# A change to a kernel

A Trainium2 kernel in raw Bass. Each change is traced through the code before it is run; then its result is given, and at the end why.

## The inputs

The reference program's inputs, by name, type and shape:

~~~text
x: float32 [128, 64, 1024]
itok_B_8_3872: int32 [128]
L0_cond_log_dt: float32 [64]
L0_cond_C: float32 [64, 64, 2]
L0_cond_log_A_real: float32 [64, 64]
L0_cond_A_imag: float32 [64, 64]
L0_cond_D: float32 [64]
L0_ffn_route_w: float32 [8, 1024]
L0_ffn_A: float32 [8, 16, 1024]
L0_ffn_Bw: float32 [8, 1024, 16]
~~~

## The kernel

This version passes the check below. Parts that the changes do not touch are left out, as marked.

~~~python
import concourse.bass as bass
import numpy as np
from concourse import mybir
from contextlib import ExitStack
F32 = mybir.dt.float32
F32R = mybir.dt.float32r
I32 = mybir.dt.int32
ALU = mybir.AluOpType
ACT = mybir.ActivationFunctionType
AX = mybir.AxisListType
P = 128
ROUND = 12582912.0
TURN = 6.283185
def conv_ffn_kernel(nc, x, lens, log_dt, Cw, log_A_real, A_imag, D, route_w, Aw, Bw, out):
    B, H, L = x.shape
    N = A_imag.shape[1]
    E, R, _ = Aw.shape
    ER = E * R
    NB = L // P
    NE = NB // 2
    Q = 2 * P
    NS = NE - 1
    NW = ER + E
    HALF = L // 2
    G16 = 16
    assert B == P and 2 * N == P and ER == P and HALF == 512 and H % 8 == 0
    ctx = ExitStack()
    with ctx:
        def sb(name, shape, dt=F32):
            return ctx.enter_context(nc.sbuf_tensor(name, shape, dt))
        def bank(name):
            return ctx.enter_context(nc.psum_tensor(name, [P, 512], F32))
        def sem(name):
            return ctx.enter_context(nc.semaphore(name))
# ... lines 35 to 55 left out
        V, VH, VL, RHO = range(4)
# ... lines 57 to 61 left out
        RHO_PARTS = [(0, H // 8), (H // 8, 3 * H // 8), (H // 2, H // 2)]
# ... lines 63 to 82 left out
        CA = sb("CA", [H, 2, N])
# ... lines 84 to 117 left out
        Y = sb("Y", [P, 2, NE, P])
# ... lines 119 to 126 left out
        kdram = nc.dram_tensor("kdram", [2, P + Q], F32, kind="Internal").ap()
# ... lines 128 to 130 left out
        psZ = bank("psZ")
# ... lines 132 to 134 left out
        def psK(h):
            return psX[h.n][0:2, 0:P] if h.n < 2 else psZ[0:2, 384:384 + P]
# ... lines 137 to 173 left out
        frac1_done = sem("frac1_done")
        frac2_done = sem("frac2_done")
        frac_done = sem("frac_done")
        wave_done = sem("wave_done")
        wave1_done = sem("wave1_done")
        grev_done = sem("grev_done")
        ghi_done = sem("ghi_done")
        glo_done = sem("glo_done")
        mx_done = sem("mx_done")
        b_mm = sem("b_mm")
        kcol_done = sem("kcol_done")
        k_turned = sem("k_turned")
        krow_done = sem("krow_done")
        bhi_done = sem("bhi_done")
        blo_done = sem("blo_done")
        thi_done = sem("thi_done")
        tlo_done = sem("tlo_done")
        xt_done = sem("xt_done")
        xhi_done = sem("xhi_done")
        xeven_done = sem("xeven_done")
        xlo_even = sem("xlo_even")
        xlo_odd = sem("xlo_odd")
        s_mm = sem("s_mm")
        s0_copied = sem("s0_copied")
        brought_done = sem("brought_done")
        s_carried = sem("s_carried")
        shi_done = sem("shi_done")
        slo_done = sem("slo_done")
        y_mm = sem("y_mm")
        y_masked = sem("y_masked")
        z_mm = sem("z_mm")
        top_done = sem("top_done")
        rank_done = sem("rank_done")
        best_done = sem("best_done")
        gate_done = sem("gate_done")
        wh_done = sem("wh_done")
        wh_turned = sem("wh_turned")
        whi_done = sem("whi_done")
        wlo_done = sem("wlo_done")
        up_mm = sem("up_mm")
        added = sem("added")
        block = ctx.enter_context(nc.Block())
        class Head:
            def __init__(self, n):
                self.n = n
                self.half = n // 2
                self.quarter = n // 4
                self.s2 = n % 2
                self.s4 = n % 4
                self.there = 0 <= n < H
        def is_head(h, *numbers):
            return h.n in numbers
        def exponents(eng, start, n):
            heads = slice(start, start + n)
            eng.tensor_tensor(rho16[:, heads, :],
                              tab1[:, RHO, heads].rearrange("p (h a) -> p h a", a=1).to_broadcast([P, n, G16]),
                              grid16[:, :].rearrange("p (a g) -> p a g", a=1).to_broadcast([P, n, G16]),
                              ALU.mult).then_inc(rho_done, 1)
        def need(eng, s, count):
            if count > 0:
                eng.wait_ge(s, count)
        def run_steps(step):
            for i in range(H + 1):
                step(lambda d, i=i: Head(i + d))
        def col(t, h):
            return t[:, h.n:h.n + 1]
        def eo(t, j):
            return t[:, j, :]
        @block.sync
        def _(sp):
            sp.dma_start(logs[:, 0:N], log_A_real).then_inc(in_logs, 16)
            sp.dma_start(A_im[:, :], A_imag).then_inc(in_par, 16)
            sp.dma_start(C_nat[:, :, :], Cw).then_inc(in_par, 16)
            def head_rows(t, h):
                return bass.AP(t.tensor, h.n * L, [[H * L, P], [1, L]])
            def load_x(h):
                need(sp, added, (h.n - 3) * 2)
                sp.dma_start(xt[h.s4][:, :], head_rows(x, h)).then_inc(x_in[h.s4], 16)
            def write_kernel(h):
                need(sp, krow_done, h.n + 1)
                need(sp, t_in[h.s2], h.half * 16)
                sp.dma_start(bass.AP(kdram.tensor, h.s2 * (P + Q), [[P, 2], [1, P]]),
                             krow[h.s2][:, :]).then_inc(k_out[h.s2], 16)
            def skew_kernel(h):
                need(sp, thi_done, h.n - 1)
                need(sp, tlo_done, h.n - 1)
                need(sp, k_out[h.s2], h.half * 16 + 16)
                sp.dma_start(Traw[h.s2][:, :],
                             bass.AP(kdram.tensor, h.s2 * (P + Q), [[1, P], [1, Q]])
                             ).then_inc(t_in[h.s2], 16)
            def store_half(h, j):
                need(sp, added, h.n * 2 + j + 1)
                half = slice(j * 512, (j + 1) * 512)
                sp.dma_start(bass.AP(out.tensor, h.n * L + j * 512, [[H * L, P], [1, 512]]),
                             ost[h.s2][:, half]).then_inc(o_out[h.s2], 16)
            def step(head):
                if head(2).there:
                    load_x(head(2))
                    write_kernel(head(2))
                    skew_kernel(head(2))
            load_x(Head(0))
            sp.dma_start(A_nat[:, :], Aw.rearrange("e r d -> (e r) d")).then_inc(in_A, 16)
            sp.dma_start(route_nat[:, :], route_w).then_inc(in_rw, 16)
            sp.wait_ge(zero_row, 2)
            sp.dma_start(Dcol[P - 1:P, :], D.rearrange("(a h) -> a h", a=1)).then_inc(in_D, 16)
            for s in range(2):
                sp.dma_start(kdram[s:s + 1, Q:Q + P], zeros[:, :]).then_inc(pad_done, 16)
            with nc.allow_non_contiguous_dma(reason="expert rows of 16"):
                for e in range(E):
                    sp.dma_start(B_nat[:, :, e * R:(e + 1) * R],
                                 Bw[e].rearrange("(j p) r -> p j r", p=P)).then_inc(in_B, 16)
            sp.dma_start(lens_i[:, :], lens.partition_broadcast(P)).then_inc(in_len, 16)
            load_x(Head(1))
            sp.wait_ge(pad_done, 32)
            for n in range(2):
                write_kernel(Head(n))
                skew_kernel(Head(n))
            run_steps(step)
            for j in range(2):
                store_half(Head(H - 1), j)
            for s in range(2):
                sp.wait_ge(o_out[s], 16 * (H // 2 + s))
                sp.wait_ge(k_out[s], 16 * (H // 2))
                sp.wait_ge(t_in[s], 16 * (H // 2))
        @block.gpsimd
        def _(pool):
# ... lines 300 to 324 left out
            def over(t):
                return t.rearrange("h (a n) -> h a n", a=1).to_broadcast([H, 2, N])
            pool.wait_ge(in_par, 32)
            pool.tensor_tensor(sq[:, 1, :], Ai, Ai, ALU.mult).then_inc(g_set, 1)
            pool.tensor_tensor(cprod[:, 1, :, :], C_parts, over(Ai), ALU.mult).then_inc(g_set, 1)
            pool.wait_ge(exps_set, 1)
            pool.tensor_tensor(sq[:, 0, :], ar, ar, ALU.mult).then_inc(g_set, 1)
            pool.wait_ge(g_set, 3)
            pool.tensor_tensor(den[:, :], sq[:, 0, :], sq[:, 1, :], ALU.add).then_inc(den_set, 1)
            pool.tensor_tensor(cprod[:, 0, :, :], C_parts, over(ar), ALU.mult).then_inc(g_set, 1)
            pool.wait_ge(g_set, 4)
            pool.tensor_tensor(Craw[:, 0, :], cprod[:, 0, 0, :], cprod[:, 1, 1, :], ALU.subtract).then_inc(g_set, 1)
            pool.tensor_tensor(Craw[:, 1, :], cprod[:, 0, 1, :], cprod[:, 1, 0, :], ALU.add).then_inc(g_set, 1)
            pool.wait_ge(g_set, 6)
            pool.wait_ge(tab_done, 1)
            exponents(pool, *RHO_PARTS[1])
            pool.wait_ge(rden_set, 2)
            pool.tensor_tensor(CA[:, :, :], Craw[:, :, :], over(rden[:, :]), ALU.mult).then_inc(ca_set, 1)
            exponents(pool, *RHO_PARTS[2])
            def turn_parts(h):
                need(pool, whole_done, h.n + 1)
                need(pool, frac2_done, h.n - 1)
                pool.tensor_tensor(frac1[h.s2][:, :], whole[h.s2][:, :], turns_h[h.s2][:, :],
                                   ALU.subtract).then_inc(frac1_done, 1)
            def g_table(h):
                need(pool, wave_done, h.n + 1)
                need(pool, grev_done, h.n)
                pool.tensor_tensor(
                    wave1[:, :].rearrange("p (a b) -> p a b", b=G16),
                    wave[h.s2][:, :].rearrange("p (a b) -> p a b", b=G16),
                    magP[:, h.n:h.n + 1, :].rearrange("p a (b c) -> p (a b) c", c=1)
                    .to_broadcast([P, G16, G16]), ALU.mult).then_inc(wave1_done, 1)
                need(pool, wave1_done, h.n + 1)
                need(pool, b_mm, h.n - 1)
                need(pool, ghi_done, h.n - 1)
                need(pool, glo_done, h.n - 1)
                pool.tensor_tensor(
                    Grev[h.s2][:, :].rearrange("p (a b) -> p a b", b=G16),
                    wave1[:, :].rearrange("p (a b) -> p a b", b=G16),
                    magQ[:, h.n:h.n + 1, :].to_broadcast([P, G16, G16]),
                    ALU.mult).then_inc(grev_done, 1)
            def g_lo(h):
                need(pool, ghi_done, h.n + 1)
                need(pool, y_mm, (h.n - 3) * 2)
                pool.tensor_tensor(Glo[h.s4][:, :], Grev[h.s2][:, ::-1], Ghi[h.s4][:, :].bitcast(F32),
                                   ALU.subtract).then_inc(glo_done, 1)
            def t_lo(h):
                need(pool, thi_done, h.n + 1)
                need(pool, y_mm, (h.n - 1) * 2)
                pool.tensor_tensor(Tlo[h.s2][:, :, :].rearrange("p a b -> p (a b)"), Traw[h.s2][:, ::-1],
                                   Thi[h.s2][:, :, :].rearrange("p a b -> p (a b)").bitcast(F32),
                                   ALU.subtract).then_inc(tlo_done, 1)
            def x_lo(h):
                need(pool, xeven_done, h.n + 1)
                need(pool, y_mm, (h.n - 1) * 2)
                pool.tensor_tensor(Xlo[h.s2][:, 0, :], xeven[:, :], Xhi[h.s2][:, 0, :].bitcast(F32),
                                   ALU.subtract).then_inc(xlo_even, 1)
            def s_lo(h):
                need(pool, shi_done, h.n + 1)
                need(pool, y_mm, (h.n - 1) * 2)
                pool.tensor_tensor(Slo[h.s2][:, :], Sf[h.s2][:, :], Shi[h.s2][:, :].bitcast(F32),
                                   ALU.subtract).then_inc(slo_done, 1)
            def step(head):
                if head(0).there and not is_head(head(0), 0):
                    s_lo(head(0))
                if head(1).there:
                    x_lo(head(1))
                if head(3).there:
                    g_table(head(3))
                if head(1).there:
                    t_lo(head(1))
                if head(3).there:
                    g_lo(head(3))
                if head(4).there:
                    turn_parts(head(4))
            first = [Head(n) for n in range(4)]
            turn_parts(first[0])
            x_lo(first[0])
            pool.wait_ge(mag_done, 2)
            g_table(first[0])
            turn_parts(first[1])
            g_table(first[1])
            g_lo(first[0])
            turn_parts(first[2])
            g_lo(first[1])
            t_lo(first[0])
            g_table(first[2])
            s_lo(first[0])
            turn_parts(first[3])
            g_lo(first[2])
            run_steps(step)
        @block.scalar
        def _(act):
            with nc.allow_non_contiguous_dma(reason="64 numbers"):
                act.dma_start(logs[:, N:N + 1], log_dt.rearrange("(h a) -> h a", a=1)).then_inc(in_logs, 16)
            act.wait_ge(cols_set, 2)
            act.activation(warm[:, :], quarter[:, :], ACT.Sin)
            def turns(h):
                need(act, frac1_done, h.n - 1)
                need(act, whole_done, h.n - 1)
                act.activation(turns_h[h.s2][:, :], egrid[:, :], ACT.Identity,
                               scale=col(tab1[:, VH, :], h), bias=quarter[:, :]).then_inc(turns_done, 1)
                act.activation(turns_t[h.s2][:, :], egrid[:, :], ACT.Identity,
                               scale=col(tab1[:, V, :], h), bias=quarter[:, :]).then_inc(turns_done, 1)
            def sines(h):
                need(act, frac_done, h.n + 1)
                need(act, wave1_done, h.n - 1)
                act.activation(wave[h.s2][:, :], fraction[h.s2][:, :], ACT.Sin, scale=TURN).then_inc(wave_done, 1)
            def g_hi(h):
                need(act, grev_done, h.n + 1)
                need(act, y_mm, (h.n - 3) * 2)
                act.activation(Ghi[h.s4][:, :], Grev[h.s2][:, ::-1], ACT.Copy).then_inc(ghi_done, 1)
            def m_matrix(h):
                need(act, b_mm, h.n - 1)
                for j, table in enumerate((M0, M1)):
                    act.activation(Mx[h.s2][:, j * N:(j + 1) * N], twin[:, j * N:(j + 1) * N], ACT.Copy,
                                   scale=col(tab2[:, table, :], h)).then_inc(mx_done, 1)
                act.activation(Mx[h.s2][:, P:P + 1], col(tab2[:, CK, :], h), ACT.Copy).then_inc(mx_done, 1)
            def b_hi(h):
                need(act, b_mm, h.n + 1)
                need(act, k_turned, h.n - 1)
                act.activation(kcol[h.s2][:, 0:1], psB[:, 0, P:P + 1], ACT.Copy).then_inc(kcol_done, 1)
                act.activation(kcol[h.s2][:, 1:2], psB[:, 1, P:P + 1], ACT.Identity,
                               bias=Dcol[:, h.n:h.n + 1]).then_inc(kcol_done, 1)
                need(act, s_mm, h.n - 1)
                act.activation(Bhi[h.s2][:, :, :], psB[:, :, 0:P], ACT.Copy).then_inc(bhi_done, 1)
            def k_row(h):
                need(act, k_turned, h.n + 1)
                need(act, wh_turned, h.n - 2)
                need(act, k_out[h.s2], h.half * 16)
                act.activation(krow[h.s2][:, :], psK(h), ACT.Copy).then_inc(krow_done, 1)
            def t_hi(h):
                need(act, t_in[h.s2], h.half * 16 + 16)
                need(act, y_mm, (h.n - 1) * 2)
                act.activation(Thi[h.s2][:, :, :].rearrange("p a b -> p (a b)"), Traw[h.s2][:, ::-1],
                               ACT.Copy).then_inc(thi_done, 1)
            def x_hi(h, j):
                need(act, xt_done, h.n * 2 + j + 1)
                need(act, y_mm, (h.n - 1) * 2)
                act.activation(eo(Xhi[h.s2], j), psX[j][:, :], ACT.Copy).then_inc(xhi_done, 1)
            def x_even(h):
                need(act, xlo_even, h.n)
                act.activation(xeven[:, :], psX[0][:, :], ACT.Copy).then_inc(xeven_done, 1)
            def store(h):
                need(act, added, h.n * 2 + 2)
                act.dma_start(bass.AP(out.tensor, h.n * L, [[H * L, P], [1, L]]),
                              ost[h.s2][:, :]).then_inc(o_out[h.s2], 16)
            def first_state(h):
                need(act, s_mm, h.n + 1)
                need(act, shi_done, h.n - 1)
                need(act, slo_done, h.n - 1)
                act.activation(Sf[h.s2][:, 0:P], psS[:, 0:P], ACT.Copy).then_inc(s0_copied, 1)
            def s_hi(h):
                need(act, s_carried, h.n * 2 + 2)
                need(act, y_mm, (h.n - 1) * 2)
                act.activation(Shi[h.s2][:, :], Sf[h.s2][:, :], ACT.Copy).then_inc(shi_done, 1)
            def w_hi(h):
                need(act, wh_turned, h.n + 1)
                need(act, up_mm, (h.n - 1) * 2)
                act.activation(whi[h.s2][:, :], psWh, ACT.Copy).then_inc(whi_done, 1)
            def step(head):
                if head(0).there and not is_head(head(0), 0):
                    first_state(head(0))
                if head(4).there:
                    turns(head(4))
                if head(3).there:
                    m_matrix(head(3))
                if head(-2).there:
                    store(head(-2))
                if head(1).there and not is_head(head(0), 0):
                    x_hi(head(1), 0)
                    x_hi(head(1), 1)
                if head(0).there and not is_head(head(0), 0):
                    s_hi(head(0))
                if head(1).there and not is_head(head(0), 0):
                    x_even(head(1))
                if head(2).there:
                    b_hi(head(2))
                if head(3).there:
                    sines(head(3))
                if head(2).there:
                    k_row(head(2))
                if head(1).there:
                    t_hi(head(1))
                if head(-1).there:
                    w_hi(head(-1))
                if head(3).there:
                    g_hi(head(3))
            first = [Head(n) for n in range(4)]
            x_hi(first[0], 0)
            x_hi(first[0], 1)
            x_even(first[0])
            act.wait_ge(tabs_turned, 1)
            act.activation(tab1[:, :, :], psY[0][:, 0:4 * H].rearrange("p (t h) -> p t h", h=H),
                           ACT.Copy).then_inc(tab_done, 1)
            act.wait_ge(phases_done, 1)
            act.activation(sine[:, :, :], phase[:, :, :], ACT.Sin, scale=TURN).then_inc(sines_done, 1)
            act.activation(sine_half[:, :, :], phase[:, :, :], ACT.Sin, scale=TURN / 2).then_inc(sines_done, 1)
            act.wait_ge(consts, 10)
            act.wait_ge(tab_done, 1)
            turns(first[0])
            act.wait_ge(rho_done, 3)
            act.activation(magP[:, :, :], rho16[:, :, :], ACT.Exp, scale=float(G16)).then_inc(mag_done, 1)
            act.activation(magQ[:, :, :], rho16[:, :, :], ACT.Exp).then_inc(mag_done, 1)
            sines(first[0])
            act.wait_ge(tabs_turned, 2)
            act.activation(tab2[:, :, :], psY[1][:, 0:5 * H].rearrange("p (t h) -> p t h", h=H),
                           ACT.Copy).then_inc(tab_done, 1)
            act.wait_ge(tab_done, 2)
            m_matrix(first[0])
            turns(first[1])
            m_matrix(first[1])
            act.wait_ge(in_D, 16)
            b_hi(first[0])
            k_row(first[0])
            sines(first[1])
            turns(first[2])
            g_hi(first[0])
            b_hi(first[1])
            k_row(first[1])
            g_hi(first[1])
            for j in range(2):
                act.wait_ge(b_turned, j + 1)
                act.activation(Bw_hi[:, j * 512:(j + 1) * 512], psY[j][:, :],
                               ACT.Copy).then_inc(bhi_set, 1)
            t_hi(first[0])
            first_state(first[0])
            sines(first[2])
            m_matrix(first[2])
            x_hi(first[1], 0)
            x_hi(first[1], 1)
            x_even(first[1])
            turns(first[3])
            s_hi(first[0])
            g_hi(first[2])
            run_steps(step)
        @block.vector
        def _(dve):
            count = [0]
            def link(ins, but=0):
                count[0] += 1
                ins.then_inc(v_set, 1)
                dve.wait_ge(v_set, count[0] - but)
            TS, TT, STT = dve.tensor_scalar, dve.tensor_tensor, dve.scalar_tensor_tensor
            LOG2E, LN2_HI, LN2_LO = 1.4426950408889634, 0.693359375, -2.12194440e-4
            TAYLOR = (1 / 720, 1 / 120, 1 / 24, 1 / 6, 0.5, 1.0)
            def horner(p, r, c):
                return STT(p, p, c, r, ALU.add, ALU.mult)
# ... lines 573 to 649 left out
            def over(t):
                return t.rearrange("h (a n) -> h a n", a=1).to_broadcast([H, 2, N])
            def whole_turns(h):
                need(dve, turns_done, h.n * 2 + 2)
                need(dve, frac1_done, h.n - 1)
                dve.tensor_scalar(whole[h.s2][:, :], turns_t[h.s2][:, :], ROUND, ROUND,
                                  ALU.add, ALU.subtract).then_inc(whole_done, 1)
            def fractions(h):
                need(dve, frac1_done, h.n + 1)
                need(dve, frac_done, h.n)
                dve.scalar_tensor_tensor(frac2[:, :], egrid[:, :], col(tab1[:, VL, :], h), frac1[h.s2][:, :],
                                         ALU.mult, ALU.add).then_inc(frac2_done, 1)
            def clamp(h):
                need(dve, frac2_done, h.n + 1)
                need(dve, wave_done, h.n - 1)
                dve.tensor_scalar(fraction[h.s2][:, :], frac2[:, :], -0.5, 0.5,
                                  ALU.max, ALU.min).then_inc(frac_done, 1)
            def x_lo(h):
                need(dve, xhi_done, h.n * 2 + 2)
                need(dve, y_mm, (h.n - 1) * 2)
                dve.tensor_tensor(eo(Xlo[h.s2], 1), psX[1][:, :], eo(Xhi[h.s2], 1).bitcast(F32),
                                  ALU.subtract).then_inc(xlo_odd, 1)
            def largest(h):
                need(dve, z_mm, h.n + 1)
                need(dve, gate_done, h.n)
                dve.reduce_max(top[:, :], psZ[:, 0:E], axis=AX.X).then_inc(top_done, 1)
            def first_largest(h):
                need(dve, top_done, h.n + 1)
                dve.scalar_tensor_tensor(rank[:, :], psZ[:, 0:E], top[:, :], desc[:, :],
                                         ALU.is_equal, ALU.mult).then_inc(rank_done, 1)
            def first_best(h):
                need(dve, rank_done, h.n + 1)
                dve.reduce_max(best[:, :], rank[:, :], axis=AX.X).then_inc(best_done, 1)
            def gates(h):
                need(dve, best_done, h.n + 1)
                need(dve, wh_done, h.n)
                dve.tensor_scalar(gate[:, :], rank[:, :], best[:, :], top[:, :],
                                  ALU.is_equal, ALU.mult).then_inc(gate_done, 1)
            def gated(h):
                need(dve, gate_done, h.n + 1)
                need(dve, wh_turned, h.n)
                dve.tensor_tensor(wh[:, :].rearrange("p (e r) -> p e r", r=R),
                                  psZ[:, E:NW].rearrange("p (e r) -> p e r", r=R),
                                  gate[:, :].rearrange("p (e a) -> p e a", a=1)
                                  .to_broadcast([P, E, R]), ALU.mult).then_inc(wh_done, 1)
            def carry(h):
                need(dve, s0_copied, h.n + 1)
                for j in range(NS - 1):
                    need(dve, s_carried, h.n * 2 + j)
                    old, new = slice(j * P, (j + 1) * P), slice((j + 1) * P, (j + 2) * P)
                    for to, fr in ((slice(0, N), slice(N, P)), (slice(N, P), slice(0, N))):
                        dve.scalar_tensor_tensor(brought[to, :], Sf[h.s2][fr, old],
                                                 tab2[fr, BR, h.n:h.n + 1], psS[to, new],
                                                 ALU.mult, ALU.add).then_inc(brought_done, 1)
                    need(dve, brought_done, h.n * 4 + j * 2 + 2)
                    dve.scalar_tensor_tensor(Sf[h.s2][:, new], Sf[h.s2][:, old], col(tab2[:, LR, :], h),
                                             brought[:, :], ALU.mult, ALU.add).then_inc(s_carried, 1)
            def b_lo(h):
                need(dve, bhi_done, h.n + 1)
                need(dve, s_mm, h.n - 1)
                dve.tensor_tensor(Blo[h.s2][:, :, :], psB[:, :, 0:P], Bhi[h.s2][:, :, :].bitcast(F32),
                                  ALU.subtract).then_inc(blo_done, 1)
            def w_lo(h):
                need(dve, whi_done, h.n + 1)
                need(dve, up_mm, (h.n - 1) * 2)
                dve.tensor_tensor(wlo[h.s2][:, :], psWh, whi[h.s2][:, :].bitcast(F32),
                                  ALU.subtract).then_inc(wlo_done, 1)
            def cut(h, j):
                need(dve, y_mm, h.n * 2 + j + 1)
                need(dve, z_mm, h.n)
                dve.tensor_tensor(Y[:, j, :, :].rearrange("p a b -> p (a b)"), psY[j][:, :],
                                  mask[:, j, :, :].rearrange("p a b -> p (a b)"),
                                  ALU.mult).then_inc(y_masked, 1)
            def add(h, j):
                need(dve, up_mm, h.n * 2 + j + 1)
                need(dve, x_in[h.s4], h.quarter * 16 + 16)
                need(dve, o_out[h.s2], h.half * 16)
                half = slice(j * 512, (j + 1) * 512)
                dve.tensor_tensor(ost[h.s2][:, half], psO[j][:, :], xt[h.s4][:, half],
                                  ALU.add).then_inc(added, 1)
            def step(head):
                if head(0).there:
                    carry(head(0))
                if is_head(head(0), 0):
                    whole_turns(head(3))
                    x_lo(head(1))
                if head(-1).there:
                    largest(head(-1))
                if head(3).there:
                    fractions(head(3))
                if head(-1).there:
                    first_largest(head(-1))
                if head(3).there:
                    clamp(head(3))
                if head(-1).there:
                    first_best(head(-1))
                    gates(head(-1))
                    gated(head(-1))
                if head(1).there and not is_head(head(0), 0):
                    x_lo(head(1))
                if head(2).there:
                    b_lo(head(2))
                if head(-1).there:
                    w_lo(head(-1))
                if head(4).there:
                    whole_turns(head(4))
                if head(0).there:
                    cut(head(0), 0)
                    cut(head(0), 1)
                if head(-1).there:
                    add(head(-1), 0)
                    add(head(-1), 1)
            first = [Head(n) for n in range(4)]
            dve.wait_ge(v_set, count[0])
            dve.wait_ge(sines_done, 2)
            link(TT(Lm1[:, 1, :], e1, sine[:, 0, :], ALU.mult), 1)
            link(STT(cm1[:, :, :], sine_half[:, :, :], -2.0, sine_half[:, :, :], ALU.mult, ALU.mult), 1)
            link(TT(pack2[:, BR, 0, :], sine[:, 1, :], e256, ALU.mult), 1)
            link(TT(em1[:, :], e1, cm1[:, 0, :], ALU.mult), 1)
            link(STT(pack2[:, LR, 0, :], cm1[:, 1, :], 1.0, e256, ALU.add, ALU.mult), 1)
            link(STT(Lm1[:, 0, :], e1, -1.0, em1[:, :], ALU.add, ALU.add), 1)
            whole_turns(first[0])
            dve.wait_ge(ca_set, 1)
            link(TT(prod[:, 1, :, :], CA[:, :, :], over(Lm1[:, 1, :]), ALU.mult), 1)
            link(TS(Lre[:, :], Lm1[:, 0, :], 1.0, None, ALU.add), 1)
            link(TT(prod[:, 0, :, :], CA[:, :, :], over(Lm1[:, 0, :]), ALU.mult))
            link(TT(pack2[:, CK, 0, :], prod[:, 0, 0, :], prod[:, 1, 1, :], ALU.subtract), 1)
            link(TT(pack2[:, CK, 1, :], prod[:, 0, 1, :], prod[:, 1, 0, :], ALU.add))
            link(dve.tensor_copy(pack2[:, LR, 1, :], pack2[:, LR, 0, :]), 1)
            link(TS(pack2[:, BR, 1, :], pack2[:, BR, 0, :], -1.0, None, ALU.mult), 1)
            fractions(first[0])
            link(TT(prod[:, 0, :, :], pack2[:, CK, :, :], over(Lre[:, :]), ALU.mult), 1)
            link(TT(prod[:, 1, :, :], pack2[:, CK, :, :], over(Lm1[:, 1, :]), ALU.mult))
            clamp(first[0])
            link(TT(pack2[:, M0, 0, :], prod[:, 0, 0, :], prod[:, 1, 1, :], ALU.subtract), 1)
            link(TT(pack2[:, M1, 0, :], prod[:, 0, 1, :], prod[:, 1, 0, :], ALU.add))
            dve.tensor_copy(pack2[:, M0, 1, :], pack2[:, M1, 0, :]).then_inc(pack2_done, 1)
            TS(pack2[:, M1, 1, :], pack2[:, M0, 0, :], -1.0, None, ALU.mult).then_inc(pack2_done, 1)
            whole_turns(first[1])
            x_lo(first[0])
            fractions(first[1])
            clamp(first[1])
            dve.wait_ge(w_turned, 1)
            dve.tensor_copy(Wt[:, 0:4, E:NW], psZ[:, :].rearrange("p (c w) -> p c w", w=P)).then_inc(w_done, 1)
            dve.tensor_copy(Wt[:, 4:8, E:NW], psO[1][:, :].rearrange("p (c w) -> p c w", w=P)).then_inc(w_done, 1)
            dve.tensor_copy(Wt[:, :, 0:E], psS[:, 0:NB * E].rearrange("p (c w) -> p c w", w=E)).then_inc(w_done, 1)
            b_lo(first[0])
            whole_turns(first[2])
            dve.wait_ge(in_len, 16)
            link(dve.tensor_copy(lens_f[:, :], lens_i[:, :]))
            for c in range(NB):
                TS(mask[:, c % 2, c // 2, :], lens_f[:, :], posn[:, c:c + 1], None,
                   ALU.is_gt).then_inc(mask_done, 1)
            b_lo(first[1])
            fractions(first[2])
            clamp(first[2])
            for j in range(2):
                dve.wait_ge(bhi_set, j + 1)
                TT(Bw_lo[:, j * 512:(j + 1) * 512], psY[j][:, :],
                   Bw_hi[:, j * 512:(j + 1) * 512].bitcast(F32), ALU.subtract).then_inc(blo_set, 1)
            dve.wait_ge(mask_done, NB)
            dve.wait_ge(tab_done, 2)
            run_steps(step)
        @block.tensor
        def _(pe):
            def three(dst, pairs, first, last):
                n = 3 * len(pairs)
                i = 0
                for (ah, al), (bh, bl) in pairs:
                    for a, b in ((ah, bh), (ah, bl), (al, bh)):
                        mm = pe.matmul(dst, a, b, start=first and i == 0, stop=last and i == n - 1,
                                       skip_group_check=True)
                        i += 1
                return mm
            def turn_x(h, j):
                need(pe, x_in[h.s4], h.quarter * 16 + 16)
                need(pe, *((xlo_odd, h.n) if j else (xeven_done, h.n)))
                if is_head(h, 1):
                    pe.wait_ge(krow_done, j + 1)
                for c in range(NE):
                    at = (2 * c + j) * P
                    last = pe.transpose(psX[j][:, c * P:(c + 1) * P], xt[h.s4][:, at:at + P], ident[:, :])
                last.then_inc(xt_done, 1)
            def project(h, j):
                need(pe, y_masked, h.n * 2 + j + 1)
                if j == 0:
                    need(pe, wlo_done, h.n)
                    need(pe, krow_done, min(h.n + 3, H))
                for c in range(NE):
                    last = pe.matmul(psZ[:, 0:NW], Y[:, j, c, :], Wt[:, 2 * c + j, :],
                                     start=(j == 0 and c == 0), stop=(j == 1 and c == NE - 1),
                                     skip_group_check=True)
                if j == 1:
                    last.then_inc(z_mm, 1)
            def bring(h):
                need(pe, xhi_done, h.n * 2 + 2)
                need(pe, xlo_even, h.n + 1)
                need(pe, xlo_odd, h.n + 1)
                need(pe, bhi_done, h.n + 1)
                need(pe, blo_done, h.n + 1)
                need(pe, s_carried, h.n * 2)
                w = NS * P
                three(psS[:, 0:w],
                      [((Bhi[h.s2][:, j, :], Blo[h.s2][:, j, :]), (Xhi[h.s2][:, j, 0:w], Xlo[h.s2][:, j, 0:w]))
                       for j in range(2)], True, True).then_inc(s_mm, 1)
            def inputs(h):
                need(pe, added, (h.n - 3) * 2 - 1)
                need(pe, blo_done, h.n)
                need(pe, mx_done, h.n * 3 + 3)
                need(pe, grev_done, h.n + 1)
                for j in range(2):
                    last = pe.matmul(psB[:, j, :], Grev[h.s2][:, j * P:(j + 1) * P],
                                     Mx[h.s2][:, :], start=True, stop=True, skip_group_check=True)
                last.then_inc(b_mm, 1)
            def turn_k(h):
                need(pe, kcol_done, h.n * 2 + 2)
                need(pe, krow_done, h.n)
                if h.n < 2:
                    need(pe, *((xlo_odd, 1) if h.n else (xeven_done, 1)))
                need(pe, wh_done, h.n - 2)
                need(pe, wlo_done, h.n - 3)
                pe.transpose(psK(h), kcol[h.s2][:, :], ident[:, :]).then_inc(k_turned, 1)
            def within(h, j):
                need(pe, thi_done, h.n + 1)
                need(pe, tlo_done, h.n + 1)
                T = [(Thi[h.s2][:, j, :], Tlo[h.s2][:, j, :]) for j in range(2)]
                X = [(Xhi[h.s2][:, j, :], Xlo[h.s2][:, j, :]) for j in range(2)]
                if is_head(h, 0):
                    pe.wait_ge(blo_set, j + 1)
                need(pe, y_masked, h.n * 2 - 1 + j)
                three(psY[j][:, :], [(T[0], X[j])] + [(T[1], X[0])] * j, True, False)
            def from_states(h):
                need(pe, shi_done, h.n + 1)
                need(pe, slo_done, h.n + 1)
                need(pe, glo_done, h.n + 1)
                for j in range(2):
                    G = tuple(g[h.s4][:, j * P:(j + 1) * P] for g in (Ghi, Glo))
                    three(psY[j][:, P:512], [(G, (Shi[h.s2][:, :], Slo[h.s2][:, :]))],
                          False, True).then_inc(y_mm, 1)
            def turn_wh(h):
                need(pe, wh_done, h.n + 1)
                need(pe, wlo_done, h.n)
                pe.transpose(psWh, wh[:, :], ident[:, :]).then_inc(wh_turned, 1)
            def up(h, ahead):
                need(pe, whi_done, h.n + 1)
                need(pe, wlo_done, h.n + 1)
                if ahead.there:
                    need(pe, blo_done, ahead.n + 1)
                for j in range(2):
                    need(pe, added, h.n * 2 - 1 + j)
                    half = slice(j * 512, (j + 1) * 512)
                    three(psO[j][:, :], [((whi[h.s2][:, :], wlo[h.s2][:, :]),
                                          (Bw_hi[:, half], Bw_lo[:, half]))],
                          True, True).then_inc(up_mm, 1)
            def step(head):
                if head(0).there:
                    bring(head(0))
                if head(-1).there:
                    project(head(-1), 0)
                    project(head(-1), 1)
                if head(1).there:
                    turn_x(head(1), 0)
                    turn_x(head(1), 1)
                if head(2).there and not is_head(head(0), 0):
                    inputs(head(2))
                if head(0).there:
                    within(head(0), 0)
                    within(head(0), 1)
                if is_head(head(0), 0):
                    inputs(head(2))
                if head(2).there:
                    turn_k(head(2))
                if head(-1).there:
                    turn_wh(head(-1))
                if head(0).there:
                    from_states(head(0))
                if head(-1).there:
                    up(head(-1), head(2))
            def turn_tables(pack, bank_, n):
                for t in range(n):
                    last = pe.transpose(bank_[:, t * H:(t + 1) * H],
                                        pack[:, t, :, :].rearrange("h a n -> h (a n)"), ident[0:H, 0:H])
                last.then_inc(tabs_turned, 1)
            first = [Head(n) for n in range(2)]
            pe.wait_ge(consts, 10)
            turn_x(first[0], 0)
            turn_x(first[0], 1)
            pe.wait_ge(pack1_done, 1)
            turn_tables(pack1, psY[0], 4)
            pe.wait_ge(in_A, 16)
            pe.wait_ge(in_rw, 16)
            for c in range(NB):
                cols = slice((c % 4) * P, (c % 4 + 1) * P)
                pe.transpose((psO[1] if c // 4 else psZ)[:, cols], A_nat[:, c * P:(c + 1) * P], ident[:, :])
            for c in range(NB):
                last = pe.transpose(psS[:, c * E:(c + 1) * E], route_nat[:, c * P:(c + 1) * P],
                                    ident[0:E, 0:E])
            last.then_inc(w_turned, 1)
            pe.wait_ge(pack2_done, 2)
            turn_tables(pack2, psY[1], 5)
            inputs(first[0])
            turn_k(first[0])
            pe.wait_ge(in_B, 16 * E)
            for c in range(NB):
                cols = slice((c % 4) * P, (c % 4 + 1) * P)
                if c % 4 == 0:
                    pe.wait_ge(tab_done, c // 4 + 1)
                last = pe.transpose(psY[c // 4][:, cols], B_nat[:, c, :], ident[:, :])
                if c % 4 == 3:
                    last.then_inc(b_turned, 1)
            inputs(first[1])
            turn_k(first[1])
            pe.wait_ge(w_done, 3)
            run_steps(step)
_INS = ['x', 'itok_B_8_3872', 'L0_cond_log_dt', 'L0_cond_C', 'L0_cond_log_A_real', 'L0_cond_A_imag',
        'L0_cond_D', 'L0_ffn_route_w', 'L0_ffn_A', 'L0_ffn_Bw']
def kernel(**inputs):
    import numpy as _np
    import concourse.bacc as _bacc
    from concourse import mybir as _mybir
    from concourse.bass_utils import run_bass_kernel_spmd as _run
    nc = _bacc.Bacc("TRN2", target_bir_lowering=False, num_devices=1)
    arrays, args = {}, []
    for name in _INS:
        a = _np.ascontiguousarray(inputs[name])
        arrays[f"in_{name}_dram"] = a
        args.append(nc.dram_tensor(f"in_{name}_dram", a.shape, _mybir.dt.from_np(a.dtype), kind="ExternalInput").ap())
    shape = inputs['x'].shape
    args.append(nc.dram_tensor("out_0_dram", shape, _mybir.dt.float32, kind="ExternalOutput").ap())
    conv_ffn_kernel(nc, *args)
    r = _run(nc, [arrays], core_ids=[0])
    return r.results[0]["out_0_dram"]
~~~

## The check

Each version is built for the chip and then run in the instruction-level simulator with its race detector on. The run must end, and the outputs must be finite and agree with the reference within bounds. A version can fail by a data race, a semaphore race, a deadlock, NaN or inf, wrong values, a read of memory that it has not written, or a refusal by the build. The simulator fills memory that was never written with NaN and refuses most reads of bytes that still belong to an earlier tile. The race detector takes semaphore waits and drains, with what follows from them, as order. Queue order serves between TensorE's matmuls and transposes, except in the row-tile case below; on another engine it does not order a compute instruction's write after an earlier compute instruction's read, whatever the distance. It also counts as data races, when nothing orders them, two engines on one PSUM bank and 32-partition quadrant, reads included; two matmuls from different row tiles of one tiling mode into one bank and quadrant; and two Pool instructions in which different Q7 cores both read or both write the same 16 partitions, the cores being counted from each operand's start partition. A wait on an engine's compute instruction covers its earlier compute instructions. Most reads of SBUF or PSUM bytes last written under another tensor's name are refused, padding included.

## Change 1, to the kernel above

~~~diff
--- before.py
+++ after.py
@@ -233,7 +233,7 @@
             if count > 0:
                 eng.wait_ge(s, count)
         def run_steps(step):
-            for i in range(H + 1):
+            for i in range(H + 2):
                 step(lambda d, i=i: Head(i + d))
         def col(t, h):
             return t[:, h.n:h.n + 1]
@@ -385,6 +385,8 @@
                 pool.tensor_tensor(Slo[h.s2][:, :], Sf[h.s2][:, :], Shi[h.s2][:, :].bitcast(F32),
                                    ALU.subtract).then_inc(slo_done, 1)
             def step(head):
+                if head(3).there and not is_head(head(0), 0):
+                    turn_parts(head(3))
                 if head(0).there and not is_head(head(0), 0):
                     s_lo(head(0))
                 if head(1).there:
@@ -395,8 +397,6 @@
                     t_lo(head(1))
                 if head(3).there:
                     g_lo(head(3))
-                if head(4).there:
-                    turn_parts(head(4))
             first = [Head(n) for n in range(4)]
             turn_parts(first[0])
             x_lo(first[0])
@@ -489,25 +489,24 @@
                     turns(head(4))
                 if head(3).there:
                     m_matrix(head(3))
-                if head(-2).there:
-                    store(head(-2))
+                if head(-3).there:
+                    store(head(-3))
+                if head(0).there and not is_head(head(0), 0):
+                    s_hi(head(0))
                 if head(1).there and not is_head(head(0), 0):
                     x_hi(head(1), 0)
                     x_hi(head(1), 1)
-                if head(0).there and not is_head(head(0), 0):
-                    s_hi(head(0))
-                if head(1).there and not is_head(head(0), 0):
                     x_even(head(1))
                 if head(2).there:
                     b_hi(head(2))
                 if head(3).there:
                     sines(head(3))
+                if head(-1).there:
+                    w_hi(head(-1))
                 if head(2).there:
                     k_row(head(2))
                 if head(1).there:
                     t_hi(head(1))
-                if head(-1).there:
-                    w_hi(head(-1))
                 if head(3).there:
                     g_hi(head(3))
             first = [Head(n) for n in range(4)]
@@ -728,11 +727,16 @@
                 dve.tensor_tensor(ost[h.s2][:, half], psO[j][:, :], xt[h.s4][:, half],
                                   ALU.add).then_inc(added, 1)
             def step(head):
+                if head(3).there and not is_head(head(0), 0):
+                    whole_turns(head(3))
                 if head(0).there:
                     carry(head(0))
                 if is_head(head(0), 0):
                     whole_turns(head(3))
                     x_lo(head(1))
+                if head(-2).there:
+                    add(head(-2), 0)
+                    add(head(-2), 1)
                 if head(-1).there:
                     largest(head(-1))
                 if head(3).there:
@@ -751,14 +755,9 @@
                     b_lo(head(2))
                 if head(-1).there:
                     w_lo(head(-1))
-                if head(4).there:
-                    whole_turns(head(4))
                 if head(0).there:
                     cut(head(0), 0)
                     cut(head(0), 1)
-                if head(-1).there:
-                    add(head(-1), 0)
-                    add(head(-1), 1)
             first = [Head(n) for n in range(4)]
             dve.wait_ge(v_set, count[0])
             dve.wait_ge(sines_done, 2)
@@ -904,6 +903,8 @@
             def step(head):
                 if head(0).there:
                     bring(head(0))
+                if head(-2).there:
+                    up(head(-2), head(1))
                 if head(-1).there:
                     project(head(-1), 0)
                     project(head(-1), 1)
@@ -923,8 +924,6 @@
                     turn_wh(head(-1))
                 if head(0).there:
                     from_states(head(0))
-                if head(-1).there:
-                    up(head(-1), head(2))
             def turn_tables(pack, bank_, n):
                 for t in range(n):
                     last = pe.transpose(bank_[:, t * H:(t + 1) * H],
~~~

### Trace

1. The hunks, in order.
- `run_steps`: one more step, i = 0..H+1, on all five engines.
- Pool `step`: `turn_parts` moves from the end (head 4) to the start of the next step (head 3, skipped at i = 0). Touches `whole_done`, `frac1_done`, `frac2_done`, `frac1`.
- ACT `step`: `store` goes from head −2 to −3 (`added`, `o_out`, `ost`). `s_hi` moves before `x_hi`. `w_hi` moves before `k_row` and `t_hi` (`psWh`, `psK`, `whi_done`, `krow_done`).
- DVE `step`: `whole_turns` moves to the start of the next step. `add` goes from head −1 at the end to head −2 after `carry` (`psO`, `xt`, `ost`, `added`).
- PE `step`: `up(head(-1), head(2))` at the end becomes `up(head(-2), head(1))` after `bring` (`psO`, `up_mm`, `blo_done`).

2. Is each head still served once per function? DVE: prologue `whole_turns` 0, 1, 2; step 0 does head 3 through `is_head`; step i ≥ 1 does i+3. Pool: prologue `turn_parts` 0..3; step 1 does 4; step H−4 does H−1. `up(i−2)` and `add(i−2)` run for i = 2..H+1, heads 0..H−1. `store(i−3)` runs for i = 3..H+1, heads 0..H−2, and SP's `store_half` does H−1. The closing waits `16 * (H // 2 + s)` see H/2 stores on slot 0 and H/2 − 1 + 2 on slot 1. The counts match.

3. Does the turns chain close a cycle? DVE step i opens with `whole_turns(i+3)`, which needs `turns_done` 2(i+3)+2. ACT's `turns(i+3)` is in step i−1 and needs `frac1_done` and `whole_done` at i+2, heads up to i+1, from step i−2. Pool step i opens with `turn_parts(i+3)`, which needs `whole_done` i+4 from that first DVE instruction, and `frac2_done` i+2, from DVE step i−2. At i = 1: `turns(4)` in ACT step 0, `whole_turns(4)`, `turn_parts(4)`, then `fractions(4)` later in DVE step 1. Every wait points backwards.

4. Does the late `add` block anything? PE step 2: `bring(2)`, then `up(0, 3)`, which needs `whi_done` 1, `wlo_done` 1 and `blo_done` 4. All come from step 1. DVE step 2: `carry(2)` needs `first_state(2)`, the first ACT instruction of step 2, which needs `bring(2)`. Then `add(0, 0)` needs `up_mm` 1. `inputs(4)`, later in PE step 2, has `need(pe, added, (h.n - 3) * 2 - 1)` = 1, met by `add(0, 0)`. SP `load_x(4)` needs `added` 2; `turn_x(4)` is only in PE step 3. `add(i−2)` needs `o_out` at `h.half * 16`, the store of head i−4, issued in ACT step i−1 after `add(i−4)` of step i−2. Last trip: `up(H−1)` has no head ahead, and `add(H−1)` needs the store of H−3 from step H. No stall here.

5. Are `psO`, `psB`, `ost` and `xt` still guarded? The definition of `psB` is left out. On PE the order up(n), inputs(n+4), up(n+1) is kept; only `bring` changed sides of `up`, and it writes `psS`. `up` waits `blo_done` at `ahead.n + 1` with ahead = h+3, the same offset as before, and `added` at `h.n * 2 - 1 + j` for the earlier read of `psO[j]`. `ost[s2]` is rewritten only after `need(dve, o_out[h.s2], h.half * 16)`. `xt[s4]` is reloaded only after `need(sp, added, (h.n - 3) * 2)`, both adds of head h−4. These are explicit waits and hold in the new order.

6. `s_hi(i)` before `x_hi(i+1)`: `s_hi` needs `s_carried` 2i+2 from `carry(i)`, which stands before DVE's `x_lo(i+1)` and needs nothing from `x_hi(i+1)`. It touches SBUF only. `x_even(i+1)` reads `psX[0]` and DVE's `x_lo` reads `psX[1]`, another bank. Closed.

7. `w_hi(i−1)` before `k_row(i+2)`: a cycle? `w_hi` needs `wh_turned` i. PE reaches `turn_wh(i−1)` after `turn_k(i+2)`, which needs `kcol_done` from `b_hi(i+2)` (earlier on ACT), `krow_done` i+2 (`k_row(i+1)`, step i−1) and `wh_done` i (`gated(i−1)`, DVE step i, needing only `project(i−1)`). So `w_hi` can start, and `k_row` follows.

8. Where does `psWh` lie? Its definition is left out. The printed lines tie it to `psZ`:
- `bank` allocates `[P, 512]` fp32, one full bank. `psX[0..1]`, `psY[0..1]`, `psO[0..1]`, `psZ` and `psS` are eight, and the Trainium skill, PSUM — Partial Sum Buffer, gives eight banks. `psWh` must be a view of one of them.
- `k_row` reads `psK(h)` = `psZ[0:2, 384:384 + P]` and waits `need(act, wh_turned, h.n - 2)`. That transpose writes only `psWh`; `k_row` shares no data with it.
- `project` writes only `psZ` and waits `need(pe, wlo_done, h.n)`, the last reader of `psWh`.
- `turn_k` writes `psK` and waits `wlo_done` at `h.n - 3`.
All three waits serve only to keep engines apart on one bank, so `psWh` is read as part of `psZ`, over all 128 partitions.

9. What ordered ACT's `k_row(i+2)` against DVE's `w_lo(i−1)` before? `w_lo` has `need(dve, whi_done, h.n + 1)`. In the old order `k_row(i+2)` came before `w_hi(i−1)` on ACT, and a wait on an engine's compute instruction covers its earlier compute instructions. That was the only link.

10. Is there a link now? Take i = 1. ACT runs `w_hi(0)`, raising `whi_done` to 1, then `k_row(3)`, which reads `psZ` because 3 ≥ 2.
- `k_row(3)` waits `k_turned` 4, `wh_turned` 1 and `k_out[1]` 16. `turn_k(3)` waited `wlo_done` 0, which is no wait. `turn_wh(0)` waited `wlo_done` 0. `k_out[1]` 16 is the prologue's `write_kernel(1)`. `w_hi(0)` waited `up_mm` −2, no wait. Nothing puts it after `w_lo(0)`.
- `w_lo(0)` waits `whi_done` 1. The DVE instructions before it wait at most on `bhi_done` 4 and `xhi_done` 6, both raised before `k_row(3)`. Nothing puts it after `k_row(3)`.
So ACT reads partitions 0..1 of the bank while DVE reads partitions 0..127 of it; both touch quadrant 0. The Trainium skill, PSUM — Partial Sum Buffer, states that a ScalarE read with a VectorE read on one bank and quadrant collides even at disjoint columns, and the check counts it as a data race. Both instructions are released by the same `w_hi`. The gap repeats for i = 1..H−3.

11. Remaining neighbours on `psZ`. `w_hi(i−1)` follows `gated(i−1)` through `wh_done` and `wh_turned`. `project(i)` waits both `krow_done` i+3 and `wlo_done` i, so the next write is safe. No buffer, operand or semaphore is added, so the build has nothing new to refuse.

12. Weighing. Counts, termination and the SBUF buffers hold. One fault remains: `k_row(3)` and `w_lo(0)` in step 1 have no order on any schedule. It rests on `psWh` sharing the bank of `psZ`, which the bank count and three printed waits support. The forecast is a PSUM bank conflict reported as a data race in step 1.

Verdict before the run: it fails with a data race (chance of passing: 6 in 100).

### Result

The version failed with a data race.

~~~text
PsumBankConflict: PSUM bank conflict (core 0): DVE READ(psZ) and the earlier Activation READ(psZ) both use PSUM bank 5, partitions 0-31, and nothing orders them: the earlier instruction is Activation instruction #78 and engine DVE is only synchronized with Activation instructions through #77.
Prior Instruction I-2288 : ACT Activation wait:S[k_out1]>=16 out=[dt.float32@krow1_set:[[128, 2], [1, 128]]] in=[dt.float32@psZ_set+384:[[512, 2], [1, 128]], 0, 1, 0] func=ActivationFunctionType.Copy  update:S[krow_done]++1
Current Instruction I-5409 : DVE TensorTensor wait:S[whi_done]>=1 out=[dt.float32r@wlo0_set:[[128, 128], [1, 128]]] in=[dt.float32@psZ_set+256:[[512, 128], [1, 128]], dt.float32@whi0_set:[[128, 128], [1, 128]]] op=AluOpType.subtract  update:S[wlo_done]++1
~~~

## Trying a fix

Step 10 found it: the `psZ_set+384` read updating `krow_done` is `k_row(3)`, Activation #78; the `psZ_set+256` read updating `wlo_done` is `w_lo(0)`, synchronized only through #77, `w_hi(0)`. `k_row` must wait for `w_lo`, which lets `w_hi` stay early.

~~~diff
--- before.py
+++ after.py
@@ -451,5 +451,5 @@
             def k_row(h):
                 need(act, k_turned, h.n + 1)
-                need(act, wh_turned, h.n - 2)
+                need(act, wlo_done, h.n - 2)
                 need(act, k_out[h.s2], h.half * 16)
                 act.activation(krow[h.s2][:, :], psK(h), ACT.Copy).then_inc(krow_done, 1)
~~~

`k_row(i+2)` now waits `wlo_done` i, so it follows `w_lo(i-1)`, and through `whi_done` also `turn_wh(i-1)`, which the replaced wait covered. The new risk is a cycle. `w_lo(i-1)` needs `w_hi(i-1)`; the DVE instructions before it need `b_hi(i+2)`, the `x_hi` pair and `krow_done` i+2, all earlier on ACT. `project(i)` and `turn_k(i+3)` still guard the next writes. A hidden fault around left-out buffers remains possible but looks unlikely. Chance of passing: 91 in 100.

The patched version passed the check.

The run confirms that the wait orders the two reads, and no hidden fault showed; no chip ran the patched version. The patch cures the race. The overlap of `k_row(i+2)` with `w_lo(i-1)` that it rules out was the fault itself, but it also puts `t_hi` and `g_hi` behind that wait. A `krow_done` wait in `w_lo` at `min(h.n + 4, H)` is another place to mend, not run, so "must wait" in the try is too strong: either order of the two reads would do. The moved hunks passed only together, so none is proven alone.

## Why change 1 failed

The deciding rule stands in the check and in the Trainium skill, PSUM — Partial Sum Buffer, which agree: two engines may not use one bank and quadrant at once, reads included, even at disjoint columns. In the passing kernel `k_row` preceded `w_hi`, so `w_lo`'s `whi_done` wait covered it.

A chip would be harmed too where the reads overlap: that page reports `PSUM_COLLISION`, status 1004, and mostly wrong data for colliding readers (not run).

The trace in hindsight. Step 10 decided it, building on step 9.

Step 7 is false in "`gated(i−1)`, DVE step i, needing only `project(i−1)`". `gated` also waits `wh_turned` at i−1 and `gate_done` at i, and it queues behind `carry(i)` and `add(i−2)`. The conclusion of no cycle survives.

Step 8 inferred the place of `psWh` from waits and from a bank count that rested on left-out definitions; the message settles it inside `psZ`. Step 5 rested on the unseen `psB`; the patched version keeps that PE order, which clears it for the check. The repeat for i = 1..H−3 recounts correctly, but no run tested it alone. The trace named no second fault.

To carry over. When instructions are reordered within one engine's queue, check for each one that moved behind a semaphore increment whether another engine's wait on that increment was what covered it. In PSUM, make the check by bank and quadrant, across all views of one bank, reads against reads included.
